# A change to a kernel

A Trainium2 kernel in raw Bass for eight cores. Each change is traced through the code before it is run; then its result is given, and at the end why.

## The inputs

From the reference program:

~~~python
kernel_name = 'mk_prb_d2_jaxref_1024_1f14f0'
~~~

The reference program's inputs, by name, type and shape, before any split over the cores:

~~~text
L0_attn_x: float32 [16, 2048, 1024]
L0_attn_Wq: float32 [1024, 1024]
L0_attn_Wk: float32 [1024, 1024]
L0_attn_Wv: float32 [1024, 1024]
L0_attn_Wg: float32 [1024, 1024]
L0_attn_bg: float32 [1024]
L0_attn_Wo: float32 [1024, 1024]
L0_ffn_W1: float32 [4096, 1024]
L0_ffn_b1: float32 [4096]
L0_ffn_W2: float32 [1024, 4096]
L0_ffn_b2: float32 [1024]
L1_attn_Wq: float32 [1024, 1024]
L1_attn_Wk: float32 [1024, 1024]
L1_attn_Wv: float32 [1024, 1024]
L1_attn_Wo: float32 [1024, 1024]
L1_attn_xsa_scale: float32 [1]
L1_ffn_W1: float32 [4096, 1024]
L1_ffn_b1: float32 [4096]
L1_ffn_W2: float32 [1024, 4096]
L1_ffn_b2: float32 [1024]
~~~

## The kernel

This version passes the check below. Parts that the changes do not touch are left out, as marked.

~~~python
import os
from contextlib import ExitStack
import numpy as np
import ml_dtypes
import concourse.bass as bass
import concourse.mybir as mybir
# ... lines 7 to 12 stand in the diff
H = 16
HD = 64
D = 1024
FF = 4096
P = 128
NB = 16
NBB = 8
NF = 8
# ... lines 21 to 24 left out
W_SHAPES = {
    "L0_attn_Wq": [D, D], "L0_attn_Wk": [D, D], "L0_attn_Wv": [D, D],
    "L0_attn_Wg": [D, D], "L0_attn_bg": [D], "L0_attn_Wo": [D, D],
    "L0_ffn_W1": [FF, D], "L0_ffn_b1": [FF], "L0_ffn_W2": [D, FF],
    "L0_ffn_b2": [D],
    "L1_attn_Wq": [D, D], "L1_attn_Wk": [D, D], "L1_attn_Wv": [D, D],
    "L1_attn_Wo": [D, D], "L1_attn_xsa_scale": [1],
# ... lines 32 to 37 stand in the diff
    blk = np.zeros((P, P), dtype=np.float32)
    blk[:64, :64] = 1.0
    blk[64:, 64:] = 1.0
    return {
        "c_ident": np.eye(P, dtype=np.float32).astype(bf),
        "c_mask": np.triu(np.ones((P, P), dtype=np.float32)).astype(bf),
# ... lines 44 to 47 left out
class Eng:
# ... lines 49 to 51 left out
    def wait_ge(self, sem, val):
        if val <= 0 or self.met.get(sem.name, 0) >= val:
            return
        self.met[sem.name] = val
        self.e.wait_ge(sem, val)
class Turns:
    def __init__(self):
        self.at = {}
        self.used = 0
    def fill(self, key):
        self.at[key] = len(self.at)
        return self.at[key]
    def take(self, key):
        n = self.at[key]
        assert n == self.used, (key, n, self.used)
        self.used += 1
        return n
class Sems:
# ... lines 70 to 75 stand in the diff
    n_cores = 8
# ... lines 77 to 87 stand in the diff
    return np.concatenate([r["x_out"] for r in res.results], axis=0)
def build_program():
# ... lines 90 to 93 left out
def emit_all(nc, stack):
    K = Ctx()
    S = Sems()
    K.S = S
    K.stack = stack
    K.nc = nc
    K.pe, K.ve, K.se = Eng(nc.tensor), Eng(nc.vector), Eng(nc.scalar)
    K.sp, K.gp = Eng(nc.sync), Eng(nc.gpsimd)
# ... lines 102 to 108 stand in the diff
                    ("c_blk", P, BF16), ("c_ones", P, F32), ("c_onesb", 64, BF16)):
        cd[k] = nc.dram_tensor(k, [P, s], t, kind="ExternalInput")
    K.s_xn0 = nc.dram_tensor("s_xn0", [NT, P, D], BF16)
    K.s_of = nc.dram_tensor("s_of", [NT, P, D], BF16)
    K.s_xn1 = nc.dram_tensor("s_xn1", [NT, P, D], BF16)
# ... lines 114 to 121 stand in the diff
        return stack.enter_context(nc.sbuf_tensor(name, shape, dt))
    def sem(name):
        return stack.enter_context(nc.semaphore(name))
    K.ident = sb("ident", [P, P], BF16)
    K.mask = sb("mask", [P, P], BF16)
    K.blk = sb("blk", [P, P], BF16)
    K.ones = sb("ones", [P, P], F32)
    K.onesb = sb("onesb", [P, 64], BF16)
    K.epsc = sb("epsc", [P, 1], F32)
    K.nbg = sb("nbg", [P, 8], F32)
    K.b1c0 = sb("b1c0", [P, 32], F32)
    K.sums = sb("sums", [P, 64], F32)
    K.psum2 = sb("psum2", [P, 2], F32)
    K.ws = [sb(f"ws{i}", [P, 2], F32) for i in (0, 1)]
    K.th = sb("th", [P, 2], F32)
    K.thn = sb("thn", [P, 2], F32)
    K.s1all = sb("s1all", [P, NT], F32)
    S.c_ld = sem("c_ld")
    S.ph = sem("ph")
# ... lines 141 to 147 stand in the diff
    S.p_tern = sem("prep_tern")
    K.phase = 0
    K.wl_val = {}
    K.wl_cnt = [0, 0, 0]
    K.stg_base = [0, 0]
    with nc.allow_non_contiguous_dma(reason="one-time small bias loads"):
        sp = nc.sync
        sp.dma_start(K.ident[:], cd["c_ident"].ap()).then_inc(S.c_ld, 16)
# ... lines 156 to 163 left out
    K.n_c = 7 * 16
    S.c_rdy = sem("c_rdy")
# ... lines 166 to 182 left out
    S = K.S
# ... lines 184 to 190 left out
def bank(K, b, n=1):
    return K.ps[:, b * 512:(b + n) * 512]
def t16(K, b, dt):
    return K.ps[:, b * 512:(b + 1) * 512].bitcast(dt)
def spread_row(K, dst, row, n, b0, loaded, done):
    K.pe.wait_ge(loaded, 16)
    for i in range(n // 512):
        mm = K.nc.tensor.matmul(bank(K, b0 + i), K.ones[0:1, :], row[:, i * 512:(i + 1) * 512],
                                start=True, stop=True)
    mm.then_inc(done, 1)
    K.ve.wait_ge(done, 1)
    K.nc.vector.tensor_copy(dst, bank(K, b0, n // 512))
def by_tile(ap, t):
    return ap.rearrange("p (t j c) -> p t j c", t=t, j=8)
def prep_buffers(K, sk, tag, nw):
# ... lines 206 to 222 stand in the diff
    m = n - K.nw
    if m >= 64:
# ... lines 225 to 235 stand in the diff
    s, v = K.wl_val[(L, n)]
    K.se.wait_ge(K.S.wl[s], v)
    K.nc.scalar.activation(K.wn[s][:], K.wn[s][:], AF.Abs,
                           accum_out=K.sums[:, n:n + 1]).then_inc(K.S.p_abs, 1)
def prep_scale_pe(K, L):
    n = K.T0.fill(("scale", L))
    K.pe.wait_ge(K.S.t0e, n)
    K.pe.wait_ge(K.S.p_sum, L + 1)
    K.nc.tensor.matmul(K.ps[:, 6 * 512:6 * 512 + 2], K.ones[:], K.psum2[:],
                       start=True, stop=True).then_inc(K.S.t0, 1)
def prep_scale_ve(K, L):
    ve, S, v = K.ve, K.S, K.nc.vector
    ve.wait_ge(S.p_abs, 64 * (L + 1))
# ... lines 249 to 251 left out
    n = K.T0.take(("scale", L))
    ve.wait_ge(S.t0, n + 1)
    v.tensor_scalar(K.ws[L][:], K.ps[:, 6 * 512:6 * 512 + 2], 1.0 / (FF * D),
                    1e-8 if L == 0 else 1e-5, ALU.mult, ALU.max).then_inc(S.t0e, 1)
    v.drain()
# ... lines 257 to 298 stand in the diff
    with ExitStack() as sk:
        def sb(name, shape, dt):
            return sk.enter_context(nc.sbuf_tensor(name, shape, dt))
        def sem(name):
            return K.stack.enter_context(nc.semaphore(name))
        K.wproj = [sb("w" + c, [P, 8 * D], BF16) for c in "gvkq"]
        K.xt = [sb(f"xt{i}", [P, 2 * D], F32) for i in (0, 1)]
        K.xtok = [sb(f"xtok{i}", [P, D], BF16) for i in (0, 1)]
        K.xnb = [sb(f"xnb{i}", [P, 2 * D], BF16) for i in (0, 1)]
        K.kfm = [sb(f"kfm{i}", [P, 2 * D], BF16) for i in (0, 1)]
        K.qfm = [sb(f"qfm{i}", [P, 2 * D], BF16) for i in (0, 1)]
        K.vtok = [sb(f"vtok{i}", [P, 2 * D], BF16) for i in (0, 1)]
        K.ktok = [sb(f"ktok{i}", [P, 2 * D], BF16) for i in (0, 1)]
        K.G2 = [sb(f"G2{i}", [P, 2 * D], BF16) for i in (0, 1)]
        K.F = sb("F", [P, 2 * D], BF16)
        K.vtfm = sb("vtfm", [P, 2 * D], BF16)
        K.spg = [sb(f"spg{i}", [P, 512], F32) for i in (0, 1)]
        K.cs = [sb(f"cs{i}", [P, 513], F32) for i in (0, 1)]
        K.sm = [sb(f"sm{i}", [P, 4], F32) for i in (0, 1)]
        K.Tb = [sb(f"Tb{i}", [P, 16], F32) for i in (0, 1)]
        K.ees = sb("ees", [P, 16], F32)
        K.EE = [sb(f"EE{i}", [P, 16], F32) for i in (0, 1)]
        K.At = [sb(f"At{i}", [P, D], BF16) for i in (0, 1)]
        K.Wst = sb("Wst", [P, D], BF16)
        K.WT = sb("WT", [P, D], BF16)
        K.of = [sb(f"of{i}", [P, D], BF16) for i in (0, 1)]
        K.bn = sb("bn", [P, 24], F32)
        K.mv = sb("mv", [P, 4], F32)
        K.rl = sb("rl", [P, 2], F32)
        K.rstd = sb("rstd", [P, 2], F32)
        K.nb = sb("nb", [P, 2], F32)
        prep_buffers(K, sk, "a", 3)
        S.x_ld = [sem(f"x_ld{i}") for i in (0, 1)]
        S.xn_st = [sem(f"xn_st{i}") for i in (0, 1)]
        S.of_st = [sem(f"of_st{i}") for i in (0, 1)]
        S.wp_ld = [sem(f"wp_ld{i}") for i in range(4)]
        S.p_grp, S.a_h, S.v_h = sem("proj_done"), sem("proj_act"), sem("proj_ve")
        S.a_sp, S.v_cc, S.a_f = sem("softplus"), sem("gate_cc"), sem("gate_f")
        S.v_ee, S.a_ee = sem("ee_sum"), sem("ee_exp")
        S.v_st, S.a_rs, S.v_nb, S.a_xn = (sem("ln_stats"), sem("ln_rstd"),
                                          sem("ln_nb"), sem("ln_xn"))
        S.p_s, S.v_s = sem("score_done"), sem("score_mask")
        S.p_o, S.v_o = sem("out_done"), sem("out_gate")
        S.p_p, S.v_w = sem("state_done"), sem("state_decay")
        K.pcnt = {}
# ... lines 344 to 349 left out
        K.pcnt[(NB, 0)] = n
# ... lines 351 to 355 left out
        K.stg_base = [512, 512]
# ... lines 357 to 368 left out
def p1_pe(K):
    pe, S, t = K.pe, K.S, K.nc.tensor
    for it in range(-1, NB + 1):
        for g in range(16):
            if 0 <= it < NB:
                n = 16 * it + g
                pe.wait_ge(S.wp_ld[g // 4], 16)
                pe.wait_ge(S.t0e, K.T0.at[("x", it, 1)] + 1)
                p1_bank_free(K, n - 2)
                xb = by_tile(K.xnb[it % 2], 2)
# ... lines 379 to 389 left out
            if it + 1 < NB and g in (5, 7):
# ... lines 391 to 394 left out
                ps = t16(K, 6, BF16)
# ... lines 396 to 399 left out
            if 0 <= it < NB and g in (9, 10, 13, 14):
                c = (g - 9) % 4
                k = K.T1.fill(("v" if g < 12 else "k", it, c))
                pe.wait_ge(S.t1e, k)
                if g < 12:
                    pe.wait_ge(S.v_h, 4 * (it + 1))
                    src = K.vtfm
                else:
                    pe.wait_ge(S.a_h, 12 * it + 8)
                    src = K.kfm[it % 2]
                ps = t16(K, 7, BF16)
                for j in range(8):
                    mm = t.transpose(ps[:, j * P:(j + 1) * P],
                                     src[:, j * 256 + c * P:j * 256 + (c + 1) * P], K.ident[:])
# ... lines 414 to 422 stand in the diff
    kf, qf = K.kfm[b % 2], K.qfm[b % 2]
    if r in (0, 2):
# ... lines 425 to 428 left out
        for jj in range(4):
            col = (4 * h + jj) * 256 + c * P
            for par in (0, 1):
                rows = slice(par * 64, par * 64 + 64)
# ... lines 433 to 436 left out
    if r in (2, 4):
# ... lines 438 to 441 left out
        pe.wait_ge(S.t1e, K.T1.at[("v", b, c)] + 1)
        first = p1_first(b, c)
        if not first:
            pe.wait_ge(S.t0e, K.T0.at[("wt", b, 0) if c else ("wt", b - 1, 1)] + 1)
        at = K.At[oh % 2]
# ... lines 447 to 461 left out
    if r in (4, 5) and not p1_last(b, c):
# ... lines 463 to 465 left out
        pe.wait_ge(S.t1e, K.T1.at[("k", b, c)] + 1)
# ... lines 467 to 476 left out
    if r == 6 and not p1_last(b, c):
# ... lines 478 to 480 left out
        ps = t16(K, 6, BF16)
        for j in range(8):
            mm = t.transpose(ps[:, j * P:(j + 1) * P], K.Wst[:, j * P:(j + 1) * P], K.ident[:])
        mm.then_inc(S.t0, 1)
def p1_gp(K):
    S, g = K.S, K.nc.gpsimd
    for i, k in enumerate(("L0_attn_Wg", "L0_attn_Wv", "L0_attn_Wk", "L0_attn_Wq")):
        g.dma_start(K.wproj[i].ap().rearrange("p (j e) -> p j e", j=8),
                    K.W[k].ap().rearrange("(j p) e -> p j e", p=P)).then_inc(S.wp_ld[i], 16)
# ... lines 490 to 503 stand in the diff
        for g in range(16):
            n = 16 * it + g
            if 0 <= it < NB and g < 4:
# ... lines 507 to 531 left out
            if 0 <= it < NB and g >= 8:
                e2 = g % 4
                se.wait_ge(S.p_grp, n + 1)
                if g < 12:
                    se.wait_ge(S.p_s, 4 * (it - 1))
                    dst = K.kfm[it % 2]
                else:
                    se.wait_ge(S.p_o, 4 * (it - 1))
                    dst = K.qfm[it % 2]
                a.activation(dst[:, e2 * 512:(e2 + 1) * 512], bank(K, n % 2),
                             AF.Copy).then_inc(S.a_h, 1)
# ... lines 543 to 549 left out
            if lb < NB and g == 3:
                for tl in (0, 1):
                    se.wait_ge(S.v_nb, lb + 1)
                    if lb >= 1:
                        se.wait_ge(S.t0, K.T0.at[("x", lb - 1, tl)] + 1)
# ... lines 555 to 557 left out
            if 0 <= it < NB and g in (9, 10, 13, 14):
                c = (g - 9) % 4
                k = K.T1.take(("v" if g < 12 else "k", it, c))
                se.wait_ge(S.t1, k + 1)
# ... lines 562 to 564 left out
                dst = (K.vtok if g < 12 else K.ktok)[it % 2]
                a.activation(dst[:, c * D:(c + 1) * D], t16(K, 7, BF16),
# ... lines 567 to 574 stand in the diff
        v.memset(K.cs[i][:, 0:1], 0.0)
        v.memset(K.Tb[i][:], 0.0)
    v.drain()
    for it in range(-1, NB + 1):
        lb = it + 1
        for g in range(16):
# ... lines 581 to 591 left out
            if 0 <= it < NB and 4 <= g < 8:
# ... lines 593 to 595 left out
                if it >= 1:
                    ve.wait_ge(S.t1, K.T1.at[("v", it - 1, 1)] + 1)
# ... lines 598 to 606 left out
            if lb < NB and g in (5, 7):
                tl = (g - 5) // 2
                k = K.T0.take(("x", lb, tl))
                ve.wait_ge(S.t0, k + 1)
                ve.wait_ge(S.xn_st[lb % 2], 16 * (lb // 2))
                v.tensor_copy(K.xnb[lb % 2][:, tl * D:(tl + 1) * D],
# ... lines 613 to 623 stand in the diff
    ve.wait_ge(S.a_sp, 4 * it + g + 1)
# ... lines 625 to 627 left out
    v.tensor_tensor(T[:, 4 * g:4 * g + 4], cs[:, 128:513:128], cs[:, 0:385:128], ALU.subtract)
# ... lines 629 to 641 left out
    ve, S, v = K.ve, K.S, K.nc.vector
# ... lines 643 to 678 left out
def p1_sp(K):
    sp, S, s = K.sp, K.S, K.nc.sync
    x = K.x_in.ap().rearrange("b (n t p) d -> (b n) p t d", t=2, p=P)
    for it in range(-1, NB + 1):
# ... lines 683 to 692 left out
        if it + 1 < NB:
            n = it + 1
            sp.wait_ge(S.t0e, K.T0.at[("x", n, 1)] + 1)
# ... lines 696 to 699 left out
    for i in (0, 1):
        sp.wait_ge(S.of_st[i], 16 * NB)
        sp.wait_ge(S.xn_st[i], 16 * NB // 2)
# ... lines 703 to 709 stand in the diff
        def sb(name, shape, dt):
# ... lines 711 to 719 stand in the diff
        K.xr = [sb(f"xr{i}", [P, D], F32) for i in range(4)]
        K.xc = sb("xc", [P, D], F32)
        K.qh = sb("qh", [P, D], BF16)
        K.xn1 = sb("xn1", [P, D], BF16)
        K.qst = [sb(f"qst{i}", [P, D], BF16) for i in (0, 1)]
        K.xst = [sb(f"xst{i}", [P, D], BF16) for i in (0, 1)]
        K.b2bc = sb("b2bc", [P, D], F32)
        K.b2row = sb("b2row", [1, D], F32)
        K.bn2 = sb("bn2", [P, 48], F32)
        K.mv2 = sb("mv2", [P, 8], F32)
        K.std = sb("std", [P, 4], F32)
        K.rs2 = sb("rs2", [P, 4], F32)
        K.qm = sb("qm", [P, 4], F32)
        prep_buffers(K, sk, "b", 2)
# ... lines 734 to 740 stand in the diff
        S.x1_st = [sem(f"x1_st{i}") for i in range(4)]
        S.q_st = [sem(f"q_st{i}") for i in (0, 1)]
        S.xs_st = [sem(f"xs_st{i}") for i in (0, 1)]
        S.p_f1, S.a_g = sem("ff1_done"), sem("gelu_done")
        S.p_f2, S.v_acc = sem("ff2_done"), sem("resid_done")
        S.p_b2, S.v_b2 = sem("bias_spread"), sem("bias_copied")
        S.v_mv, S.a_sd = sem("ln1_stats"), sem("ln1_std")
        S.v_xc, S.v_q, S.a_x1 = sem("ln1_centred"), sem("ln1_q"), sem("ln1_xn")
# ... lines 749 to 752 left out
        p2_gp(K)
# ... lines 754 to 764 stand in the diff
    for n in range(NF + 1):
# ... lines 766 to 778 stand in the diff
                tl = 4 * (n - 1) + ft // 6 - 1
                if ft % 6 == 0:
                    k = K.T0.fill(("q", tl))
                    pe.wait_ge(S.t0e, k)
                    pe.wait_ge(S.v_q, tl + 1)
                    ps = t16(K, 6, BF16)
# ... lines 785 to 788 left out
                else:
                    k = K.T1.fill(("x1", tl))
                    pe.wait_ge(S.t1e, k)
                    pe.wait_ge(S.a_x1, tl + 1)
                    ps = t16(K, 7, BF16)
                    for j in range(8):
                        mm = t.transpose(ps[:, j * P:(j + 1) * P],
                                         K.xn1[:, j * P:(j + 1) * P], K.ident[:])
# ... lines 797 to 806 stand in the diff
            u = 4 * n + tt
# ... lines 808 to 811 left out
            for j in range(8):
                for hf in (0, 1):
                    t.matmul(bank(K, b0 + hf), K.ofB[:, tt * D + j * P:tt * D + (j + 1) * P],
                             K.wo[:, j * D + hf * 512:j * D + (hf + 1) * 512],
                             start=j == 0, stop=False)
            for ft in range(32):
                pe.wait_ge(S.a_g, 32 * n + ft + 1)
                pe.wait_ge(S.w2_ld[ft // 4], 16)
# ... lines 820 to 826 stand in the diff
    S, gp, g = K.S, K.gp, K.nc.gpsimd
    g.dma_start(K.wo.ap().rearrange("p (j e) -> p j e", j=8),
                K.W["L0_attn_Wo"].ap().rearrange("(j p) e -> p j e", p=P)).then_inc(S.wo_ld, 16)
    for i in range(64):
# ... lines 831 to 856 stand in the diff
        for ft in range(32):
            h = 32 * n + ft
            if n < NF:
                se.wait_ge(S.p_f1, h + 1)
# ... lines 861 to 867 left out
            if n >= 1 and ft >= 5 and ft < 26:
                tl = 4 * (n - 1) + (ft + 1) // 6 - 1
                if ft % 6 == 5:
                    se.wait_ge(S.v_xc, tl + 1)
                    if tl >= 1:
                        se.wait_ge(S.t1, K.T1.at[("x1", tl - 1)] + 1)
                    a.activation(K.xn1[:], K.xc[:], AF.Identity,
                                 scale=K.rs2[:, tl % 4:tl % 4 + 1]).then_inc(S.a_x1, 1)
                if ft % 6 == 1:
                    k = K.T1.take(("x1", tl))
                    se.wait_ge(S.t1, k + 1)
                    se.wait_ge(S.xs_st[tl % 2], 16 * (tl // 2))
# ... lines 880 to 888 stand in the diff
    for n in range(NF + 1):
        for ft in range(32):
# ... lines 891 to 894 left out
            if n >= 1 and ft % 6 == 4 and ft < 24:
# ... lines 896 to 899 left out
                v.tensor_scalar(K.xc[:], K.xr[i][:], mv[:, i, 0:1], None,
                                ALU.subtract).then_inc(S.v_xc, 1)
# ... lines 902 to 912 left out
                if tl >= 1:
                    ve.wait_ge(S.t0, K.T0.at[("q", tl - 1)] + 1)
# ... lines 915 to 917 left out
                v.tensor_scalar(K.qh[:], K.xr[i][:], RND, None,
                                ALU.subtract).then_inc(S.v_q, 1)
            if n >= 1 and ft >= 6 and ft % 6 == 0 and ft < 26:
# ... lines 921 to 924 left out
                v.tensor_copy(K.qst[tl % 2][:], t16(K, 6, BF16)).then_inc(S.t0e, 1)
            if n < NF and ft >= 28:
                tt = ft - 28
                ve.wait_ge(S.xr_ld[tt], 16 * (n + 1))
# ... lines 929 to 938 stand in the diff
            u = 4 * n + tt
# ... lines 940 to 949 left out
        v.drain().then_inc(S.v_mv, 1)
# ... lines 951 to 977 stand in the diff
                            K.s_of.ap()[4 * n:4 * n + 4].rearrange("t p c -> p t c")).then_inc(S.of_ld, 16)
            if n + 1 < NF and ft == 20:
                load_xb(n + 1)
            if n < NF and ft in (6, 12, 18, 24):
# ... lines 982 to 985 left out
            if n >= 1 and ft >= 7 and ft < 27 and ft % 6 in (1, 2):
                tl = 4 * (n - 1) + ft // 6 - 1
                if ft % 6 == 1:
                    sp.wait_ge(S.t0e, K.T0.at[("q", tl)] + 1)
                    s.dma_start(K.s_q1.ap()[tl], K.qst[tl % 2][:]).then_inc(S.q_st[tl % 2], 16)
                else:
                    sp.wait_ge(S.t1e, K.T1.at[("x1", tl)] + 1)
# ... lines 993 to 999 left out
    for i in range(4):
        sp.wait_ge(S.x1_st[i], 16 * NF)
# ... lines 1002 to 1007 left out
def phase3(K, bi):
    S, nc = K.S, K.nc
    with ExitStack() as sk:
        def sb(name, shape, dt, st=sk):
            return st.enter_context(nc.sbuf_tensor(f"{name}{bi}", shape, dt))
        def sem(name):
            return K.stack.enter_context(nc.semaphore(name))
        K.kT = sb("kT", [P, 8 * 2048], BF16)
        K.vk = sb("vk", [P, 16 * D], BF16)
        K.uT = sb("uT", [P, 8 * 2048], BF16)
        K.wqT = sb("wqT", [P, 8 * D], BF16)
        K.woT = sb("woT", [P, 8 * D], BF16)
        K.qT = sb("qT", [P, 8 * 512], BF16)
        K.xk = [sb(f"xk{i}_", [P, 4 * D], BF16) for i in (0, 1)]
        K.Oc = sb("Oc", [P, 512], F32)
        K.Dc = sb("Dc", [P, 512], F32)
        K.prod = sb("prod", [P, 512], BF16)
        K.tq = sb("tq", [P, 512], F32)
        K.Rc = sb("Rc", [P, 512], F32)
        K.ssq = sb("ssq", [P, 32], F32)
        K.lsq = sb("lsq", [P, 32], F32)
        K.rsv = sb("rsv", [P, 32], F32)
        K.nxs = sb("nxs", [P, 1], F32)
        K.xsr = sb("xsr", [1, 1], F32)
        K.shc = sb("shc", [P, 1], F32)
        K.xeps = sb("xeps", [P, 1], F32)
# ... lines 1034 to 1070 left out
def p3_pe(K, bi):
    pe, S, t = K.pe, K.S, K.nc.tensor
# ... lines 1073 to 1076 left out
    for n in range(72):
        b, s, g = n // 16, n % 16 // 4, n % 4
        ld = min(b, 4)
        p3_group_free(K, bi, n - 2)
        pe.wait_ge(S.xk_ld[ld % 2], 64 * bi + 16 * (ld // 2 + 1))
        xb = by_tile(K.xk[ld % 2], 4)
# ... lines 1083 to 1101 left out
        if n % 4 == 3 and n >= 8:
# ... lines 1103 to 1106 left out
            ps = t16(K, 6, BF16)
# ... lines 1108 to 1114 left out
    pe.wait_ge(S.t0e, K.T0.at[("u", bi, 15)] + 1)
    base = 512 * bi
    for i in range(512 + LAG):
        if i < 512:
# ... lines 1119 to 1123 left out
            for par in (0, 1):
                rows = slice(par * 64, par * 64 + 64)
# ... lines 1126 to 1152 left out
def p3_pe_fill(K, bi, i):
    pe, S, t = K.pe, K.S, K.nc.tensor
# ... lines 1155 to 1157 left out
    if kt < 8:
        qn, e = (qc + 1, p - 1) if p >= 1 else (qc, 7)
        if 1 <= qn < QC:
            u = 8 * (qn - 1) + e
            ld = 4 + qn
# ... lines 1163 to 1174 left out
    pe, S = K.pe, K.S
# ... lines 1176 to 1182 left out
def p3_pe_wo(K, bi, u, js):
    pe, S, t = K.pe, K.S, K.nc.tensor
    qc, tt, hf = u // 8, u % 8 // 2, u % 2
# ... lines 1186 to 1192 left out
        mm = t.matmul(bank(K, 7).rearrange("p (a b) -> p a b", a=4),
                      K.at[qc % 2][:, j * 512 + tt * P:j * 512 + (tt + 1) * P],
                      w[:, 4 * hf:4 * hf + 4, j, :], start=j == 0, stop=j == 7)
        if j == 7:
            mm.then_inc(S.p_wo, 1)
def p3_se(K, bi):
    se, S, a = K.se, K.S, K.nc.scalar
    for n in range(72):
# ... lines 1201 to 1206 left out
        if n < 64:
            e = 2 * s + g
            dst = K.kT[:, e * 2048 + b * 512:e * 2048 + (b + 1) * 512]
        else:
            e = n - 64
            dst = K.qT[:, e * 512:(e + 1) * 512]
# ... lines 1213 to 1221 left out
    se, S, a = K.se, K.S, K.nc.scalar
# ... lines 1223 to 1227 left out
def p3_ve(K, bi):
# ... lines 1229 to 1234 left out
    for tl in range(18):
        if tl < 16:
            for hf in (0, 1):
                ve.wait_ge(S.p_h3, 72 * bi + 4 * tl + 3 + hf)
                v.tensor_copy(K.vk[:, tl * D + hf * 512:tl * D + (hf + 1) * 512],
                              bank(K, hf)).then_inc(S.v_h3, 1)
# ... lines 1241 to 1247 left out
        if 1 <= tl < 17:
            q = tl - 1
            ve.wait_ge(S.a_rsv, 16 * bi + q + 1)
            if q >= 2:
                ve.wait_ge(S.t0, K.T0.at[("u", bi, q - 2)] + 1)
# ... lines 1253 to 1273 left out
def p3_ve_unit(K, bi, q):
# ... lines 1275 to 1277 left out
    v.tensor_copy(K.uT.ap().rearrange("p (j t) -> p j t", j=8)[:, :, q * P:(q + 1) * P],
                  t16(K, 6, BF16).rearrange("p (j t) -> p j t", j=8)).then_inc(S.t0e, 1)
# ... lines 1280 to 1305 left out
def p3_sp(K, bi):
    sp, S, s = K.sp, K.S, K.nc.sync
    def load_x(ld):
# ... lines 1309 to 1312 left out
        if ld >= 7:
            sp.wait_ge(S.p_q3, 24 * bi + 8 * (ld - 6))
        s.dma_start(K.xk[ld % 2].ap().rearrange("p (t c) -> p t c", t=4),
                    K.s_xn1.ap()[16 * bi + 4 * b:16 * bi + 4 * b + 4].rearrange("t p c -> p t c")
                    ).then_inc(S.xk_ld[ld % 2], 16)
    def load_w(dst, key, done):
        s.dma_start(dst.ap().rearrange("p (i c) -> p i c", i=8),
                    K.s_wT[key].ap().rearrange("i p c -> p i c")).then_inc(done, 16)
# ... lines 1321 to 1330 left out
    sp.wait_ge(S.t0e, K.T0.at[("u", bi, 15)] + 1)
# ... lines 1332 to 1341 left out
def p3_sp_half(K, bi, u, out):
    sp, S, s = K.sp, K.S, K.nc.sync
    tl, hf = 16 * bi + u // 2, u % 2
    cols = slice(hf * 512, (hf + 1) * 512)
    if out:
        sp.wait_ge(S.v_wo, 32 * bi + u + 1)
        s.dma_start(K.s_x2.ap()[tl][:, cols], K.xh[u % 2][:]).then_inc(S.x2_st[u % 2], 16)
    else:
        sp.wait_ge(S.x2_st[u % 2], 16 * (16 * bi + u // 2))
        s.dma_start(K.xh[u % 2][:], K.s_x1.ap()[tl][:, cols]).then_inc(S.xh_ld[u % 2], 16)
def phase4(K):
    S, nc = K.S, K.nc
    with ExitStack() as sk:
        def sb(name, shape, dt):
# ... lines 1356 to 1363 stand in the diff
        K.q2 = sb("q2", [P, FF], BF16)
        K.z = [sb(f"z{i}", [P, 512], F32) for i in (0, 1)]
        K.b1bc = sb("b1bc", [P, FF], F32)
        K.b2b1 = sb("b2b1", [P, D], F32)
        K.s1w = sb("s1w", [P, NT], F32)
        K.mx = sb("mx", [P, 8], F32)
# ... lines 1370 to 1377 stand in the diff
        S.x2_ld = [sem(f"x2_ld{i}") for i in range(3)]
        S.xo_st = [sem(f"xo_st{i}") for i in range(3)]
# ... lines 1380 to 1393 left out
def p4_pe(K):
    pe, S, t = K.pe, K.S, K.nc.tensor
    w1 = K.u1.ap().rearrange("p (i j r) -> p i j r", i=32, j=8)
    for it in range(NT + 1):
        for fc in range(8):
# ... lines 1399 to 1405 stand in the diff
                                  K.q1[it % 3][:, j * P:(j + 1) * P],
                                  w1[:, 4 * fc:4 * fc + 4, j, :], start=j == 0, stop=j == 7)
                mm.then_inc(S.p_g4, 1)
            if it >= 1 and fc % 2 == 1:
                q = fc // 2
                pe.wait_ge(S.v_q4, 4 * (it - 1) + q + 1)
                hh = K.h4[(it - 1) % 2]
                if q % 2 == 0:
                    k = K.T0.fill(("h", it - 1, q))
                    pe.wait_ge(S.t0e, k)
                    ps = t16(K, 6, BF16)
                else:
                    k = K.T1.fill(("h", it - 1, q))
                    pe.wait_ge(S.t1e, k)
                    ps = t16(K, 7, BF16)
# ... lines 1421 to 1423 left out
                mm.then_inc(S.t0 if q % 2 == 0 else S.t1, 1)
        if it >= 1:
            u = it - 1
            pe.wait_ge(S.v_o4, u - 1)
            b0 = 2 + 2 * (u % 2)
            for ft in range(32):
# ... lines 1430 to 1436 stand in the diff
                                  start=ft == 0, stop=ft == 31)
            mm.then_inc(S.p_o4, 1)
def p4_se(K):
    se, S, a = K.se, K.S, K.nc.scalar
    for it in range(NT + 1):
        for fc in range(8):
            n = 8 * it + fc
            if it < NT:
                se.wait_ge(S.v_z, n + 1)
                if it >= 2:
                    se.wait_ge(S.t0, K.T0.at[("h", it - 2, 2)] + 1)
                    se.wait_ge(S.t1, K.T1.at[("h", it - 2, 3)] + 1)
                a.activation(K.h4[it % 2][:, fc * 512:(fc + 1) * 512], K.z[n % 2][:],
                             AF.Gelu).then_inc(S.a_g4, 1)
            if it >= 1 and fc in (3, 7):
                q = fc // 2
                k = K.T1.take(("h", it - 1, q))
                se.wait_ge(S.t1, k + 1)
                a.activation(K.q2[:, q * D:(q + 1) * D], t16(K, 7, BF16),
                             AF.Copy).then_inc(S.t1e, 1)
def p4_ve(K):
# ... lines 1458 to 1460 left out
    for it in range(NT + 1):
# ... lines 1462 to 1464 left out
        for fc in range(8):
# ... lines 1466 to 1474 left out
            if it >= 1 and fc in (1, 5):
# ... lines 1476 to 1478 left out
                v.tensor_copy(K.q2[:, q * D:(q + 1) * D], t16(K, 6, BF16)).then_inc(S.t0e, 1)
        if it < NT:
# ... lines 1481 to 1491 left out
            for q in range(4):
                cols = slice(q * D, (q + 1) * D)
                v.tensor_scalar(K.hq[q % 2][:], h[:, cols], sc[:, 2:3], RND, ALU.mult, ALU.add)
                v.drain()
                v.tensor_scalar(h[:, cols], K.hq[q % 2][:], RND, None,
                                ALU.subtract).then_inc(S.v_q4, 1)
# ... lines 1498 to 1503 left out
def p4_ve_max(K, it, fc):
    K.ve.wait_ge(K.S.a_g4, 8 * it + fc + 1)
    K.nc.vector.tensor_reduce(K.mx[:, fc:fc + 1], K.h4[it % 2][:, fc * 512:(fc + 1) * 512],
                              axis=AX.X, op=ALU.max, apply_absolute_value=True)
def p4_sp(K):
    sp, S, s = K.sp, K.S, K.nc.sync
    xo = K.x_out.ap().rearrange("b (t p) d -> (b t) p d", p=P)
    def load_u(dst, src, q, done):
        s.dma_start(dst[:, q * 4 * D:(q + 1) * 4 * D].rearrange("p (t c) -> p t c", t=4),
                    src.ap()[4 * q:4 * q + 4].rearrange("t p c -> p t c")).then_inc(done[q], 16)
# ... lines 1514 to 1518 left out
    s.dma_start(K.hq[0][0:1, :], K.W["L1_ffn_b2"].ap().rearrange("(o f) -> o f", o=1)
                ).then_inc(S.b4_ld, 16)
# ... lines 1521 to 1532 stand in the diff
        s.dma_start(xo[u], K.x2[u % 3][:]).then_inc(S.xo_st[u % 3], 16)
# ... lines 1534 to 1537 left out
~~~

## The check

Each version is built for the chip and then run in the instruction-level simulator with its race detector on. The run must end, and the outputs must be finite and agree with the reference within bounds. A version can fail by a data race, a semaphore race, a deadlock, NaN or inf, wrong values, a read of memory that it has not written, or a refusal by the build. The simulator fills memory that was never written with NaN and refuses most reads of bytes that still belong to an earlier tile. The race detector takes semaphore waits and drains, with what follows from them, as order. Queue order serves between TensorE's matmuls and transposes, except in the row-tile case below; on another engine it does not order a compute instruction's write after an earlier compute instruction's read, whatever the distance. It also counts as data races, when nothing orders them, two engines on one PSUM bank and 32-partition quadrant, reads included; two matmuls from different row tiles of one tiling mode into one bank and quadrant; and two Pool instructions in which different Q7 cores both read or both write the same 16 partitions, the cores being counted from each operand's start partition. A wait on an engine's compute instruction covers its earlier compute instructions. Most reads of SBUF or PSUM bytes last written under another tensor's name are refused, padding included.

## Change 1, to the kernel above

~~~diff
--- before.py
+++ after.py
@@ -7,6 +7,7 @@
 from concourse.bass_utils import run_bass_kernel_spmd
 F32 = mybir.dt.float32
 BF16 = mybir.dt.bfloat16
+F8 = mybir.dt.float8e4
 AF = mybir.ActivationFunctionType
 ALU = mybir.AluOpType
 AX = mybir.AxisListType
@@ -32,6 +33,8 @@
     "L1_ffn_W1": [FF, D], "L1_ffn_b1": [FF], "L1_ffn_W2": [D, FF],
     "L1_ffn_b2": [D],
 }
+LAID = {"L0_ffn_W1": "rows", "L1_ffn_W1": "rows", "L0_ffn_W2": "cols", "L1_ffn_W2": "cols",
+        "L1_attn_Wk": "rows", "L1_attn_Wv": "rows", "L1_attn_Wq": "rows", "L1_attn_Wo": "rows"}
 ATTN1 = ("L1_attn_Wk", "L1_attn_Wv", "L1_attn_Wq", "L1_attn_Wo")
 def _consts():
     bf = ml_dtypes.bfloat16
@@ -70,6 +73,15 @@
     pass
 class Ctx:
     pass
+def lay_out(k, w):
+    if LAID.get(k) == "rows":
+        n = w.shape[0] // P
+        w = w.reshape(n, P, 8, P).transpose(0, 3, 2, 1).reshape(n, P, D)
+    elif LAID.get(k) == "cols":
+        w = w.T.reshape(w.shape[1] // P, P, D)
+    return np.ascontiguousarray(w)
+def dev_shape(k, s):
+    return [max(s) // P, P, D] if k in LAID else s
 def kernel(**inputs):
     x = np.ascontiguousarray(np.asarray(inputs["L0_attn_x"], dtype=np.float32))
     B, S, Dm = x.shape
@@ -77,11 +89,12 @@
     b_loc = B // n_cores
     consts = _consts()
     nc = build_program()
+    laid = {k: lay_out(k, np.asarray(inputs[k], dtype=np.float32)) for k in W_SHAPES}
     in_maps = []
     for c in range(n_cores):
         m = {"x_in": x[c * b_loc:(c + 1) * b_loc]}
         for k in W_SHAPES:
-            m[k] = np.ascontiguousarray(np.asarray(inputs[k], dtype=np.float32))
+            m[k] = laid[k]
         m.update(consts)
         in_maps.append(m)
     res = run_bass_kernel_spmd(nc, in_maps, core_ids=list(range(n_cores)))
@@ -102,7 +115,7 @@
     K.T0, K.T1 = Turns(), Turns()
     K.x_in = nc.dram_tensor("x_in", [2, 2048, D], F32, kind="ExternalInput")
     K.x_out = nc.dram_tensor("x_out", [2, 2048, D], F32, kind="ExternalOutput")
-    K.W = {k: nc.dram_tensor(k, s, F32, kind="ExternalInput")
+    K.W = {k: nc.dram_tensor(k, dev_shape(k, s), F32, kind="ExternalInput")
            for k, s in W_SHAPES.items()}
     cd = {}
     for k, s, t in (("c_ident", P, BF16), ("c_mask", P, BF16),
@@ -114,8 +127,8 @@
     K.s_q1 = nc.dram_tensor("s_q1", [NT, P, D], BF16)
     K.s_x1 = nc.dram_tensor("s_x1", [NT, P, D], F32)
     K.s_x2 = nc.dram_tensor("s_x2", [NT, P, D], F32)
-    K.s_w1t = [nc.dram_tensor(f"s_w1t{i}", [32, P, D], BF16) for i in (0, 1)]
-    K.s_w2t = [nc.dram_tensor(f"s_w2t{i}", [32, P, D], BF16) for i in (0, 1)]
+    K.s_w1t = [nc.dram_tensor(f"s_w1t{i}", [32, P, D], F8) for i in (0, 1)]
+    K.s_w2t = [nc.dram_tensor(f"s_w2t{i}", [32, P, D], F8) for i in (0, 1)]
     K.s_wT = {k: nc.dram_tensor("s_" + k + "T", [8, P, D], BF16) for k in ATTN1}
     K.ps = stack.enter_context(nc.psum_tensor("ps", [P, 4096], F32))
     def sb(name, shape, dt):
@@ -141,7 +154,6 @@
     S.t0, S.t0e = sem("t0_full"), sem("t0_free")
     S.t1, S.t1e = sem("t1_full"), sem("t1_free")
     S.wl = [sem(f"wn_ld{i}") for i in range(3)]
-    S.tl = [sem(f"tern_ld{i}") for i in range(2)]
     S.stg = [sem(f"stage_st{i}") for i in range(2)]
     S.p_abs = sem("prep_abs")
     S.p_sum = sem("prep_sum")
@@ -206,17 +218,8 @@
     nc = K.nc
     K.nw = nw
     K.wn = [sk.enter_context(nc.sbuf_tensor(f"wn{tag}{i}", [P, D], F32)) for i in range(nw)]
-    K.tern = [sk.enter_context(nc.sbuf_tensor(f"tern{tag}{i}", [P, D], BF16)) for i in (0, 1)]
-    K.stage = [sk.enter_context(nc.sbuf_tensor(f"stage{tag}{i}", [P, D], BF16)) for i in (0, 1)]
-def prep_source(K, L, n):
-    w1, w2 = K.W[f"L{L}_ffn_W1"].ap(), K.W[f"L{L}_ffn_W2"].ap()
-    m = n % 64
-    if m < 32:
-        return w1[m * P:(m + 1) * P, :]
-    m -= 32
-    if n < 64:
-        return w2[(m // 4) * P:(m // 4 + 1) * P, (m % 4) * D:(m % 4 + 1) * D]
-    return w2[:, m * P:(m + 1) * P].rearrange("(j p) c -> p j c", p=P)
+    K.below = [sk.enter_context(nc.sbuf_tensor(f"below{tag}{i}", [P, D], BF16)) for i in (0, 1)]
+    K.tern = [sk.enter_context(nc.sbuf_tensor(f"tern{tag}{i}", [P, D], F8)) for i in (0, 1)]
 def prep_load_wn(K, L, n):
     gp, S = K.gp, K.S
     s = n % K.nw
@@ -225,11 +228,8 @@
         gp.wait_ge(S.p_tern, 64 * L + m - 63)
     elif m >= 0:
         gp.wait_ge(S.p_abs, 64 * L + m + 1)
-    src = prep_source(K, L, n)
-    dst = K.wn[s][:]
-    if n >= 96:
-        dst = dst.rearrange("p (j c) -> p j c", j=8)
-    K.nc.gpsimd.dma_start(dst, src).then_inc(S.wl[s], 16)
+    w = K.W[f"L{L}_ffn_W1" if n % 64 < 32 else f"L{L}_ffn_W2"]
+    K.nc.gpsimd.dma_start(K.wn[s][:], w.ap()[n % 32]).then_inc(S.wl[s], 16)
     K.wl_val[(L, n)] = (s, K.wl_cnt[s] + 16)
     K.wl_cnt[s] += 16
 def prep_abs(K, L, n):
@@ -257,42 +257,21 @@
     v.tensor_scalar_mul(K.th[:], K.ws[L][:], 0.5)
     v.tensor_scalar_mul(K.thn[:], K.ws[L][:], -0.5)
     v.drain()
-def prep_tern(K, L, m, off):
+def prep_tern(K, L, m):
     ve, S, v = K.ve, K.S, K.nc.vector
     s, val = K.wl_val[(L, 64 + m)]
     c = 0 if m < 32 else 1
-    t = K.tern[(off + m) % 2]
     ve.wait_ge(S.wl[s], val)
-    if ("w", L, off + m - 2) in K.T1.at:
-        ve.wait_ge(S.t1, K.T1.at[("w", L, off + m - 2)] + 1)
-    v.tensor_scalar(t[:], K.wn[s][:], K.thn[:, c:c + 1], None, ALU.is_lt)
+    v.tensor_scalar(K.below[m % 2][:], K.wn[s][:], K.thn[:, c:c + 1], None, ALU.is_lt)
     v.drain()
-    v.scalar_tensor_tensor(t[:], K.wn[s][:], K.th[:, c:c + 1], t[:],
-                           ALU.is_gt, ALU.subtract).then_inc(S.p_tern, 1)
-def prep_turn_pe(K, L, k, tern_val, ld):
-    pe, S = K.pe, K.S
-    n = K.T1.fill(("w", L, k))
-    pe.wait_ge(S.t1e, n)
-    if ld is not None:
-        pe.wait_ge(S.tl[k % 2], ld)
-    if tern_val is not None:
-        pe.wait_ge(S.p_tern, tern_val)
-    ps = t16(K, 7, BF16)
-    for j in range(8):
-        mm = K.nc.tensor.transpose(ps[:, j * P:(j + 1) * P],
-                                   K.tern[k % 2][:, j * P:(j + 1) * P], K.ident[:])
-    mm.then_inc(S.t1, 1)
-def prep_evac(K, L, k):
-    se, S = K.se, K.S
-    n = K.T1.take(("w", L, k))
-    se.wait_ge(S.t1, n + 1)
-    g = k % 2
-    se.wait_ge(S.stg[g], K.stg_base[g] + 16 * (k // 2))
-    K.nc.scalar.activation(K.stage[g][:], t16(K, 7, BF16), AF.Copy).then_inc(S.t1e, 1)
-def prep_store(K, L, k, dst):
+    ve.wait_ge(S.stg[m % 2], K.stg_base[m % 2] + 16 * (m // 2))
+    v.scalar_tensor_tensor(K.tern[m % 2][:], K.wn[s][:], K.th[:, c:c + 1], K.below[m % 2][:],
+                           ALU.is_gt, ALU.subtract, saturate=False).then_inc(S.p_tern, 1)
+def prep_store(K, L, m):
     gp, S = K.gp, K.S
-    gp.wait_ge(S.t1e, K.T1.at[("w", L, k)] + 1)
-    K.nc.gpsimd.dma_start(dst, K.stage[k % 2][:]).then_inc(S.stg[k % 2], 16)
+    gp.wait_ge(S.p_tern, 64 * L + m + 1)
+    dst = K.s_w1t[L].ap()[m] if m < 32 else K.s_w2t[L].ap()[m - 32]
+    K.nc.gpsimd.dma_start(dst, K.tern[m % 2][:]).then_inc(S.stg[m % 2], 16)
 PREP1 = (0, 2, 4, 6, 8, 11, 12, 15)
 def phase1(K):
     S, nc = K.S, K.nc
@@ -414,9 +393,6 @@
                 mm.then_inc(S.t1, 1)
             if it == 8 and g == 0:
                 prep_scale_pe(K, 0)
-            if 8 <= it < NB and g in PREP1:
-                m = 8 * (it - 8) + PREP1.index(g)
-                prep_turn_pe(K, 0, m, m + 1, None)
 def p1_pe_chunk(K, b, c, r):
     pe, S, t = K.pe, K.S, K.nc.tensor
     ck = 2 * b + c
@@ -490,14 +466,11 @@
     for n in range(128):
         prep_load_wn(K, 0, n)
         if n >= 67:
-            p1_gp_store(K, n - 67)
+            prep_store(K, 0, n - 67)
     for m in range(61, 64):
-        p1_gp_store(K, m)
+        prep_store(K, 0, m)
     for i in (0, 1):
         K.gp.wait_ge(S.stg[i], 512)
-def p1_gp_store(K, m):
-    dst = K.s_w1t[0].ap()[m] if m < 32 else K.s_w2t[0].ap()[m - 32]
-    prep_store(K, 0, m, dst)
 def p1_se(K):
     se, S, a = K.se, K.S, K.nc.scalar
     for it in range(-1, NB + 1):
@@ -567,8 +540,6 @@
                              AF.Copy).then_inc(S.t1e, 1)
             if 0 <= it < 8 and g % 2 == 0:
                 prep_abs(K, 0, 8 * it + g // 2)
-            if 8 <= it < NB and g in PREP1:
-                prep_evac(K, 0, 8 * (it - 8) + PREP1.index(g))
 def p1_ve(K):
     ve, S, v = K.ve, K.S, K.nc.vector
     for i in (0, 1):
@@ -613,11 +584,11 @@
                               t16(K, 6, BF16)).then_inc(S.t0e, 1)
             if it == 8 and g == 0:
                 prep_scale_ve(K, 0)
-                prep_tern(K, 0, 0, 0)
+                prep_tern(K, 0, 0)
             if 8 <= it < NB and g in PREP1:
                 m = 8 * (it - 8) + PREP1.index(g) + 1
                 if m < 64:
-                    prep_tern(K, 0, m, 0)
+                    prep_tern(K, 0, m)
 def p1_ve_gate(K, it, g):
     ve, S, v = K.ve, K.S, K.nc.vector
     sp, cs, sm, T = K.spg[g % 2], K.cs[g % 2], K.sm[g % 2], K.Tb[it % 2]
@@ -703,7 +674,6 @@
 def p1_sp_of(K, ck):
     K.sp.wait_ge(K.S.v_o, 2 * ck + 2)
     K.nc.sync.dma_start(K.s_of.ap()[ck], K.of[ck % 2][:]).then_inc(K.S.of_st[ck % 2], 16)
-R1 = 4
 def phase2(K):
     S, nc = K.S, K.nc
     with ExitStack() as sk:
@@ -711,9 +681,9 @@
             return sk.enter_context(nc.sbuf_tensor(name, shape, dt))
         def sem(name):
             return K.stack.enter_context(nc.semaphore(name))
-        K.w2t = sb("w2t", [P, 32 * D], BF16)
+        K.w1f = sb("w1f", [P, 32 * D], F8)
+        K.w2f = sb("w2f", [P, 32 * D], F8)
         K.wo = sb("wo", [P, 8 * D], BF16)
-        K.w1r = [sb(f"w1r{i}", [P, D], BF16) for i in range(R1)]
         K.xnB = [sb(f"xnB{i}", [P, 4 * D], BF16) for i in (0, 1)]
         K.ofB = sb("ofB", [P, 4 * D], BF16)
         K.hT = sb("hT", [P, 32 * 512], BF16)
@@ -734,7 +704,8 @@
         S.w2_ld = [sem(f"w2_ld{i}") for i in range(8)]
         S.wo_ld = sem("wo_ld")
         S.b2_ld = sem("b2_ld")
-        S.w1_ld = [sem(f"w1_ld{i}") for i in range(R1)]
+        S.w1_ld = [sem(f"w1_ld{i}") for i in range(8)]
+        S.wT_cv = sem("wT_cast")
         S.xb_ld = [sem(f"xb_ld{i}") for i in (0, 1)]
         S.of_ld = sem("of_ld")
         S.xr_ld = [sem(f"xr_ld{i}") for i in range(4)]
@@ -754,11 +725,9 @@
         p2_se(K)
         p2_ve(K)
         p2_sp(K)
-def p2_prep_items(n, ft):
-    if n < 4 and ft % 4 == 1:
-        return 8 * n + ft // 4
+def p2_tern_at(n, ft):
     if 4 <= n < 8 and ft % 2 == 1:
-        return 32 + 16 * (n - 4) + ft // 2
+        return 16 * (n - 4) + ft // 2
     return None
 def p2_pe(K):
     pe, S, t = K.pe, K.S, K.nc.tensor
@@ -766,13 +735,13 @@
         for ft in range(32):
             h = 32 * n + ft
             if n < NF:
-                pe.wait_ge(S.w1_ld[h % R1], 16 * (h // R1 + 1))
+                pe.wait_ge(S.w1_ld[ft // 4], 16)
                 pe.wait_ge(S.xb_ld[n % 2], 16 * (n // 2 + 1))
                 pe.wait_ge(S.a_g, h - 1)
                 xb = by_tile(K.xnB[n % 2], 4)
                 o = bank(K, h % 2).rearrange("p (a b) -> p a b", a=4)
                 for j in range(8):
-                    mm = t.matmul(o, K.w1r[h % R1][:, j * P:(j + 1) * P], xb[:, :, j, :],
+                    mm = t.matmul(o, K.w1f[:, ft * D + j * P:ft * D + (j + 1) * P], xb[:, :, j, :],
                                   start=j == 0, stop=j == 7)
                 mm.then_inc(S.p_f1, 1)
             if n >= 1 and ft >= 6 and ft % 6 < 2 and ft < 26:
@@ -797,10 +766,6 @@
                     mm.then_inc(S.t1, 1)
             if n == 4 and ft == 0:
                 prep_scale_pe(K, 1)
-            k = p2_prep_items(n, ft)
-            if k is not None:
-                prep_turn_pe(K, 1, k, None if k < 32 else 64 + k - 31,
-                             16 * (k // 2 + 1) if k < 32 else None)
         if n == NF:
             break
         for tt in range(4):
@@ -820,7 +785,7 @@
                 for hf in (0, 1):
                     mm = t.matmul(bank(K, b0 + hf),
                                   K.hT[:, ft * 512 + tt * P:ft * 512 + (tt + 1) * P],
-                                  K.w2t[:, ft * D + hf * 512:ft * D + (hf + 1) * 512],
+                                  K.w2f[:, ft * D + hf * 512:ft * D + (hf + 1) * 512],
                                   start=False, stop=ft == 31)
             mm.then_inc(S.p_f2, 1)
 def p2_gp(K):
@@ -831,26 +796,17 @@
         prep_load_wn(K, 1, i)
         if i % 2 == 0:
             k = i // 2
-            if k >= 2:
-                p2_gp_store(K, k - 2)
-                gp.wait_ge(S.t1, K.T1.at[("w", 1, k - 2)] + 1)
-            w = K.W[ATTN1[k // 8]].ap()[(k % 8) * P:(k % 8 + 1) * P, :]
-            g.dma_start(K.tern[k % 2][:], w).then_inc(S.tl[k % 2], 16)
+            g.dma_start(K.s_wT[ATTN1[k // 8]].ap()[k % 8],
+                        K.W[ATTN1[k // 8]].ap()[k % 8]).then_inc(S.wT_cv, 16)
     for i in range(64):
         prep_load_wn(K, 1, 64 + i)
-        p2_gp_store(K, 30 + i)
-    p2_gp_store(K, 94)
-    p2_gp_store(K, 95)
+        if i >= 3:
+            prep_store(K, 1, i - 3)
+    for m in (61, 62, 63):
+        prep_store(K, 1, m)
     for i in (0, 1):
-        gp.wait_ge(S.stg[i], K.stg_base[i] + 16 * 48)
-def p2_gp_store(K, k):
-    if k < 32:
-        dst = K.s_wT[ATTN1[k // 8]].ap()[k % 8]
-    elif k < 64:
-        dst = K.s_w1t[1].ap()[k - 32]
-    else:
-        dst = K.s_w2t[1].ap()[k - 64]
-    prep_store(K, 1, k, dst)
+        gp.wait_ge(S.stg[i], K.stg_base[i] + 16 * 32)
+    gp.wait_ge(S.wT_cv, 16 * 32)
 def p2_se(K):
     se, S, a = K.se, K.S, K.nc.scalar
     for n in range(NF + 1):
@@ -880,9 +836,6 @@
                     a.activation(K.xst[tl % 2][:], t16(K, 7, BF16), AF.Copy).then_inc(S.t1e, 1)
             if n < 4 and ft % 2 == 0:
                 prep_abs(K, 1, 16 * n + ft // 2)
-            k = p2_prep_items(n, ft)
-            if k is not None:
-                prep_evac(K, 1, k)
 def p2_ve(K):
     ve, S, v = K.ve, K.S, K.nc.vector
     mv = K.mv2.ap().rearrange("p (t s) -> p t s", t=4)
@@ -929,10 +882,10 @@
                 v.tensor_tensor(K.xr[tt][:], K.xr[tt][:], K.b2bc[:], ALU.add)
             if n == 4 and ft == 0:
                 prep_scale_ve(K, 1)
-                prep_tern(K, 1, 0, 32)
-            k = p2_prep_items(n, ft)
-            if k is not None and 32 <= k < 95:
-                prep_tern(K, 1, k - 31, 32)
+                prep_tern(K, 1, 0)
+            m = p2_tern_at(n, ft)
+            if m is not None and m < 63:
+                prep_tern(K, 1, m + 1)
         if n == NF:
             break
         for tt in range(4):
@@ -951,27 +904,22 @@
 def p2_sp(K):
     sp, S, s = K.sp, K.S, K.nc.sync
     x = K.x_in.ap().rearrange("b (t p) d -> (b t) p d", p=P)
-    def load_w1(h):
-        sp.wait_ge(S.p_f1, h - R1 + 1)
-        s.dma_start(K.w1r[h % R1][:], K.s_w1t[0].ap()[h % 32]).then_inc(S.w1_ld[h % R1], 16)
+    def load_w(dst, src, q, done):
+        s.dma_start(dst[:, q * 4 * D:(q + 1) * 4 * D].rearrange("p (t c) -> p t c", t=4),
+                    src.ap()[4 * q:4 * q + 4].rearrange("t p c -> p t c")).then_inc(done[q], 16)
     def load_xb(n):
         sp.wait_ge(S.p_f1, 32 * (n - 1))
         s.dma_start(K.xnB[n % 2].ap().rearrange("p (t c) -> p t c", t=4),
                     K.s_xn0.ap()[4 * n:4 * n + 4].rearrange("t p c -> p t c")).then_inc(S.xb_ld[n % 2], 16)
     s.dma_start(K.b2row[:], K.W["L0_ffn_b2"].ap().rearrange("(o f) -> o f", o=1)).then_inc(S.b2_ld, 16)
     load_xb(0)
-    for h in range(R1):
-        load_w1(h)
+    for q in range(8):
+        load_w(K.w1f, K.s_w1t[0], q, S.w1_ld)
     for n in range(NF + 1):
         for ft in range(32):
             h = 32 * n + ft
-            if h + R1 < 32 * NF and n < NF:
-                load_w1(h + R1)
             if n == 0 and ft % 4 == 0:
-                q = ft // 4
-                s.dma_start(K.w2t[:, q * 4 * D:(q + 1) * 4 * D].rearrange("p (t c) -> p t c", t=4),
-                            K.s_w2t[0].ap()[4 * q:4 * q + 4].rearrange("t p c -> p t c")
-                            ).then_inc(S.w2_ld[q], 16)
+                load_w(K.w2f, K.s_w2t[0], ft // 4, S.w2_ld)
             if n < NF and ft == 2:
                 sp.wait_ge(S.p_f2, 4 * n)
                 s.dma_start(K.ofB.ap().rearrange("p (t c) -> p t c", t=4),
@@ -1356,8 +1304,8 @@
             return sk.enter_context(nc.sbuf_tensor(name, shape, dt))
         def sem(name):
             return K.stack.enter_context(nc.semaphore(name))
-        K.u1 = sb("u1", [P, 32 * D], BF16)
-        K.u2 = sb("u2", [P, 32 * D], BF16)
+        K.u1 = sb("u1", [P, 32 * D], F8)
+        K.u2 = sb("u2", [P, 32 * D], F8)
         K.q1 = [sb(f"q1{i}", [P, D], BF16) for i in range(3)]
         K.x2 = [sb(f"x2{i}", [P, D], F32) for i in range(3)]
         K.h4 = [sb(f"h4{i}", [P, FF], BF16) for i in (0, 1)]
@@ -1370,8 +1318,6 @@
         K.sc4 = sb("sc4", [P, 4], F32)
         K.s2 = [sb(f"s2{i}", [P, 1], F32) for i in (0, 1)]
         K.hq = [sb(f"hq{i}", [P, D], F32) for i in (0, 1)]
-        S.u1_ld = [sem(f"u1_ld{i}") for i in range(8)]
-        S.u2_ld = [sem(f"u2_ld{i}") for i in range(8)]
         S.b4_ld, S.b5_ld = sem("b4_ld"), sem("b5_ld")
         S.p_b4, S.p_b5 = sem("b2_spread"), sem("b1_spread")
         S.q1_ld = [sem(f"q1_ld{i}") for i in range(3)]
@@ -1399,7 +1345,7 @@
             n = 8 * it + fc
             if it < NT:
                 pe.wait_ge(S.q1_ld[it % 3], 16 * (it // 3 + 1))
-                pe.wait_ge(S.u1_ld[fc], 16)
+                pe.wait_ge(S.w1_ld[fc], 32)
                 pe.wait_ge(S.v_z, n - 1)
                 for j in range(8):
                     mm = t.matmul(bank(K, n % 2).rearrange("p (a b) -> p a b", a=4),
@@ -1430,7 +1376,7 @@
                 q = ft // 8
                 pe.wait_ge(S.t1e if q % 2 else S.t0e,
                            (K.T1 if q % 2 else K.T0).at[("h", u, q)] + 1)
-                pe.wait_ge(S.u2_ld[ft // 4], 16)
+                pe.wait_ge(S.w2_ld[ft // 4], 32)
                 for hf in (0, 1):
                     mm = t.matmul(bank(K, b0 + hf), K.q2[:, ft * P:(ft + 1) * P],
                                   K.u2[:, ft * D + hf * 512:ft * D + (hf + 1) * 512],
@@ -1521,12 +1467,12 @@
     s.dma_start(K.b1bc[0:1, :], K.W["L1_ffn_b1"].ap().rearrange("(o f) -> o f", o=1)
                 ).then_inc(S.b5_ld, 16)
     load_t(0)
-    load_u(K.u1, K.s_w1t[1], 0, S.u1_ld)
+    load_u(K.u1, K.s_w1t[1], 0, S.w1_ld)
     for q in range(1, 8):
-        load_u(K.u1, K.s_w1t[1], q, S.u1_ld)
+        load_u(K.u1, K.s_w1t[1], q, S.w1_ld)
     load_t(1)
     for q in range(8):
-        load_u(K.u2, K.s_w2t[1], q, S.u2_ld)
+        load_u(K.u2, K.s_w2t[1], q, S.w2_ld)
     load_t(2)
     for u in range(NT):
         sp.wait_ge(S.v_o4, u + 1)
~~~

### Trace

1. Diff, in order.
   - `F8`, `LAID`, `lay_out`, `dev_shape`, `laid`: host-side layout and new input shapes.
   - `s_w1t`, `s_w2t` become F8 in DRAM; `S.tl` is gone.
   - `K.below` (BF16 ×2) and `K.tern` (F8 ×2) replace `K.tern` and `K.stage`.
   - `prep_load_wn` reads `w.ap()[n % 32]`.
   - `prep_tern` waits on `stg` and writes F8; `prep_store` waits on `p_tern`.
   - PE turns and ScalarE evacuations through bank 7 are removed in phases 1 and 2.
   - Phase 2: `w1f`, `w2f` resident in F8, `w1_ld` ×8, `wT_cv`, and a DRAM-to-DRAM cast of the attention weights.
   - Phase 4: `u1`, `u2` in F8; `w1_ld`, `w2_ld` reused at 32.

2. Is the host layout the old transpose? Before, row tile m gave `ps[c, j*128+r] = W1[m*128+r, j*128+c]`. Now `reshape(32,128,8,128).transpose(0,3,2,1)` gives index [m, c, j, r], the same element. W2 before: the tile was `[p, j, c]` from `w2[j*128+p, m*128+c]`, and its transpose puts that at `[c, j*128+p]`. `w.T.reshape(32,128,1024)` puts `w2[d, m*128+c]` at [m, c, d]: equal. The attention weights are 1024 square, n = 8, and follow the rows case. `dev_shape` gives [32,128,1024] and [8,128,1024], which match. `L0_attn_Wo`, still read with "(j p) e", is not in `LAID`.

3. Does the scale survive? `prep_abs` sums column n over n = 0..63; 0..31 load W1 tiles and 32..63 load W2 tiles, each once. The totals are those of the same elements in another order, so only rounding moves.

4. `below`. For m, `tensor_scalar` writes `below[m%2]`, a drain follows, then `scalar_tensor_tensor` reads it: the read-after-write is closed by the drain. Could m = 2 overwrite `below[0]` while m = 0's second op still reads it? The drain inside m = 1 lies between. Values are (w > th) − (w < −th), in {−1, 0, 1}, which fp8e4 holds exactly. All operands start at partition 0, so no quadrant mismatch arises.

5. `tern` against its store. m = 0, 1: the wait is for `stg_base` + 0. m = 2: `stg[0]` ≥ 16, the store of 0. m = 63: `stg[1]` ≥ 16·31 = 496, the stores of 1..61. Each store waits `p_tern` ≥ 64L+m+1, which is its own write. The tile's next write waits for the store, so one DMA is in flight per semaphore and no intermediate count is mistaken for a full one. At the end `stg` = 512, matching `stg_base = [512, 512]`; phase 2 ends at 512 + 16·32.

6. Can the new VectorE wait on stores deadlock? Phase 1: load n waits `p_tern` ≥ n−66 (tern n−67), then that tern is stored. Tern m needs load 64+m, which needs tern m−3, and store m−2, which comes at n = m+65 after waiting for tern m−2. All indices are below m. Phase 2 (nw = 2): load 64+i has m = 62+i; from i = 2 it waits `p_tern` ≥ 64+i−1, tern i−2; `prep_store(i-3)` follows. Tern 10 needs store 8, issued at i = 11 after a wait for tern 9; again below. The tail: i = 63 stores 60, then 61, 62, 63. No cycle.

7. Loads of `wn` in pass two: the first `nw` wait `p_abs`; after them slot reuse waits `p_tern`, and the `tensor_scalar` reading the same slot was drained before that increment. Every reader is covered.

8. Are the tern calls complete? Phase 2 calls `prep_tern(K, 1, 0)` at n = 4, then m+1 for m = 16(n−4)+ft//2, giving 1..63. Phase 1 keeps 1..63.

9. Removed blocks and their waits. PE lost waits on `t1e`, `tl`, `p_tern`; ScalarE lost `t1`, `stg`; VectorE lost `t1`. `Turns` asserts that take order follows fill order: "w" keys vanish on both sides. Could a lost wait have covered another hazard? In phase 1 the turns ran only for it >= 8; iterations 0..7 ran the rest of the body without them, though with `prep_abs` on ScalarE, so those accesses likely rest on their own waits. In phase 2, "x1" turns keep `pe.wait_ge(S.t1e, k)` and `se.wait_ge(S.t1, k + 1)`. The gelu write of `hT` follows `se.wait_ge(S.p_f1, h + 1)`, which PE issues after the previous block's `hT` reads. VectorE in n = 1..3 had no removed wait, so its `xc`, `xr` and `qh` code already stood alone. Some of these waits sit in left-out lines.

10. SP lost `sp.wait_ge(S.p_f1, h - R1 + 1)`. That guarded the `w1r` ring, now gone; `w1f` is written once. `load_xb(n+1)` keeps its own `p_f1` ≥ 32n, and the `ofB` load keeps `p_f2`. The `xr` load's wait is in a left-out line.

11. Phase 2 reads: `pe.wait_ge(S.w1_ld[ft // 4], 16)` against load q covering tiles 4q..4q+3: ft = 0, 17, 31 map to q = 0, 4, 7, right. Column `ft*D + j*P` addresses tile ft. `w2_ld` is as before. Phase 4 adds 16 more per semaphore, after the phase change, and waits for 32; `u1` chunk fc covers tiles 4fc..4fc+3, matching `w1[:, 4*fc:4*fc+4]`.

12. The cast DMA: `s_wT` BF16 from F32 `K.W`, issued from GpSimd, the queue that the Trainium skill names as the one allowed to cast. 32 disjoint destinations, one semaphore, a single wait at 16·32 = 512, met only when all have landed; phase 3 reads after the phase change, as it did with the old stores.

13. Operand legality: F8 stationary with BF16 moving in FF1, BF16 stationary with F8 moving in FF2. The Trainium skill does not say whether the dtypes may differ; it does say that fp8 without DoubleRow runs at bf16 speed, so fp8 is an ordinary operand. The FF2 group still accumulates in fp32 PSUM after the bf16 `wo` matmuls. `saturate=False` cannot be checked from the page. Space: 32 + 32 KiB replaces 64 + 8 KiB in phase 2; prep buffers fall from 8 to 6 KiB; phase 4 falls by 64 KiB.

14. Weighing. No fault follows from the printed lines. The riskiest new access is the F8 `tern` write against the store of m−2, closed by `ve.wait_ge(S.stg[m % 2], K.stg_base[m % 2] + 16 * (m // 2))`. The remaining risk is a build refusal of the mixed dtypes or the saturate argument. A pass is the forecast.

Verdict before the run: it passes the check (chance of passing: 86 in 100).

### Result

The version passed the check. It also gave the right result on a Trainium2 chip.

## Why change 1 passed

A near version failed with a data race:

~~~text
RaceCondition: Single-core race (core 0)
WRITE(belowa) without proper synchronization with prior op READ(belowa) which is DVE instruction #379, but this WRITE is only synchronized with DVE instructions through #378.
Prior Instruction I-10148 : DVE TensorScalarPtr out=[dt.float8e4@terna0_set:[[1024, 128], [1, 1024]]] in=[dt.float32@wna1_set:[[1024, 128], [1, 1024]], dt.float32@th_set:[[2, 128], [1, 1]], dt.bfloat16@belowa_set:[[1024, 128], [1, 1024]]] op0=AluOpType.is_gt reverse0=False op1=AluOpType.subtract reverse1=False apply_transpose=False is_tensor_scalar_addr=False is_scalar_tensor_tensor=True is_tensor_tensor_scan=False negate_second_output=False  update:S[prep_tern]++1
[cut]
~~~

From that version to this one:

~~~diff
--- before.py
+++ after.py
@@ -219,5 +219,5 @@
     K.nw = nw
     K.wn = [sk.enter_context(nc.sbuf_tensor(f"wn{tag}{i}", [P, D], F32)) for i in range(nw)]
-    K.below = sk.enter_context(nc.sbuf_tensor(f"below{tag}", [P, D], BF16))
+    K.below = [sk.enter_context(nc.sbuf_tensor(f"below{tag}{i}", [P, D], BF16)) for i in (0, 1)]
     K.tern = [sk.enter_context(nc.sbuf_tensor(f"tern{tag}{i}", [P, D], F8)) for i in (0, 1)]
 def prep_load_wn(K, L, n):
@@ -263,8 +263,8 @@
     c = 0 if m < 32 else 1
     ve.wait_ge(S.wl[s], val)
-    v.tensor_scalar(K.below[:], K.wn[s][:], K.thn[:, c:c + 1], None, ALU.is_lt)
+    v.tensor_scalar(K.below[m % 2][:], K.wn[s][:], K.thn[:, c:c + 1], None, ALU.is_lt)
     v.drain()
     ve.wait_ge(S.stg[m % 2], K.stg_base[m % 2] + 16 * (m // 2))
-    v.scalar_tensor_tensor(K.tern[m % 2][:], K.wn[s][:], K.th[:, c:c + 1], K.below[:],
+    v.scalar_tensor_tensor(K.tern[m % 2][:], K.wn[s][:], K.th[:, c:c + 1], K.below[m % 2][:],
                            ALU.is_gt, ALU.subtract, saturate=False).then_inc(S.p_tern, 1)
 def prep_store(K, L, m):
~~~

The easiest place to break is the scratch mask in `prep_tern`. The first op writes `K.below[m % 2]`, `v.drain()` orders that write before the second op reads it, but nothing follows that second read. The next call opens with another first op.

At `it == 8`, `g == 0` the code runs `prep_tern(K, 0, 0)` and then, since 0 is in `PREP1`, at once `prep_tern(K, 0, 1)`. Between them stands only `ve.wait_ge(S.wl[s], val)` on a load. Load 65 waited on `p_abs`, so it says nothing of tile 0's read.

With one `K.below`, tile 1's write meets tile 0's read. The message names the reader: `is_gt`/`subtract` reading `belowa`, writing `terna0`, reading `wna1`. Slot 64 % 3 = 1 and 0 % 2 = 0 fit m = 0; the writer is cut off and is likely the m = 1 `tensor_scalar`. It is synchronised through #378, the read is #379.

With two buffers, `below[0]` is rewritten at m = 2, and the drain inside the m = 1 call comes after the m = 0 read. The rule that decides, from the stated check and the message: queue order on VectorE does not order a write after an earlier read. The chip run gave right values for this version; the near version on a chip: not run.

The trace in hindsight. The forecast was right. Step 4 decided it: "The drain inside m = 1 lies between" is exactly what the near version lacks. Step 14 ranked the `tern` write against its store as riskiest; that wait is needed, but the near run shows the sharper place was `below`. The result settles step 13's open doubts: mixed F8 and BF16 matmuls and `saturate=False` build, and the values agree, on the chip too. Step 9 argued from iterations 0 to 7 and from other waits while some lines were left out, and the phase-change order in steps 11 and 12 also rests on lines not printed.

To carry over. When a two-op VectorE sequence passes a scratch tile from the first op to the second and repeats, check what orders the next first op's write after the last second op's read: within one call, a drain between the two ops covers only the read after the write, so the reuse needs another drain or a semaphore wait, or a second buffer, which puts the next call's drain between the read and the rewrite.
